# A change to a kernel

A Trainium2 kernel in raw Bass. Each change is traced through the code before it is run; then its result is given, and at the end why.

## The inputs

The reference program's inputs, by name, type and shape:

~~~text
x: float32 [32, 128, 128]
ctx_1024: float32 [32, 128, 128]
L0_xattn_Wi_w: float32 [8, 384]
L0_xattn_Wi_b: float32 [8]
L0_xattn_Wf_w: float32 [8, 384]
L0_xattn_Wf_b: float32 [8]
L0_xattn_gn_w: float32 [128]
L0_xattn_gn_b: float32 [128]
L0_ffn_gate_w: float32 [128, 8]
L0_ffn_w1: float32 [8, 128, 512]
L0_ffn_w2: float32 [8, 512, 128]
L1_xattn_w_q: float32 [128, 1024]
L1_xattn_w_k: float32 [128, 1024]
L1_xattn_w_v: float32 [128, 1024]
L1_xattn_w_o: float32 [1024, 128]
L1_ffn_Win: float32 [128, 64]
L1_ffn_bin_: float32 [64]
L1_ffn_W1: float32 [64, 16]
L1_ffn_b1: float32 [64, 16]
L1_ffn_W2: float32 [64, 16]
L1_ffn_b2: float32 [64]
L1_ffn_Wout: float32 [64, 128]
L1_ffn_bout: float32 [128]
~~~

## The kernel

This version passes the check below. Parts that the changes do not touch are left out, as marked.

~~~python
from contextlib import ExitStack
import concourse.bass as bass
from concourse import mybir
F32 = mybir.dt.float32
F32R = mybir.dt.float32r
BF16 = mybir.dt.bfloat16
U32 = mybir.dt.uint32
ALU = mybir.AluOpType
ACT = mybir.ActivationFunctionType
AX = mybir.AxisListType.X
P = 128
G = 4
T = G * P
H0, D0 = 8, 16
E0, F0 = 8, 512
FC = F0 // P
NU = E0 * FC
H1, D1 = 16, 64
HQ = 4
NK = (H1 // HQ) * G
MI = 8
ROW2 = 32
BIG = 1e30
UNIT_AT = [16, 18, 20, 22, 24, 26]
LAG = 3
HS_AT = {21: 0, 25: 1, 31: 2}
MLP_AT = 8
EPS = 1e-5
class Group:
    def __init__(self, base, off=0):
        self.base, self.off = base, off
    def count(self, per, n):
        return self.base * per + (self.off * per + n)
    def known(self):
        return isinstance(self.base, int)
    def shift(self, d):
        return Group(self.base, self.off + d)
class Signal:
    def __init__(self, sem, per):
        self.sem, self.per = sem, per
    def at(self, g, n=None):
        v = g.count(self.per, self.per if n is None else n)
        return max(v, 0) if isinstance(v, int) else v
class Chain:
    def __init__(self, signal, eng):
        self.s, self.eng = signal, eng
    def begin(self, g):
        self.g, self.n = g, 0
    def link(self, ins):
        self.n += 1
        ins.then_inc(self.s.sem, 1)
        self.eng.wait_ge(self.s.sem, self.s.at(self.g, self.n))
    def end(self):
        assert self.n == self.s.per, (self.n, self.s.per)
def build(nc, x, ctx_in, Wi_w, Wi_b, Wf_w, Wf_b, gn_w, gn_b, gate_w, w1, w2, w_q, w_k, w_v, w_o,
          Win, bin_, W1, b1, W2, b2, Wout, bout, out):
    NG = x.shape[0] // G
    x_g = x.rearrange("(g b) s d -> g s b d", b=G)
    c_g = ctx_in.rearrange("(g b) s d -> g s b d", b=G)
    out_g = out.rearrange("(g b) s d -> g s b d", b=G)
    with ExitStack() as es:
        def sb(name, shape, dt=F32):
            return es.enter_context(nc.sbuf_tensor(name, shape, dt))
        def sig(name, per):
            return Signal(es.enter_context(nc.semaphore(name)), per)
        bank = [es.enter_context(nc.psum_tensor(f"bank{i}", [P, T], F32)) for i in range(8)]
        UP = bank[0:3]
        YB = bank[3:5]
        TB = bank[5]
        XB = bank[6]
        HB = bank[7]
        PTB = [XB, UP[2]]
        KB = [[UP[1], UP[0], UP[2], UP[0]]] + [[UP[1], UP[0], TB, UP[2]]] * 3
        ident = sb("ident", [P, P])
        ident_bf = sb("ident_bf", [P, P], BF16)
        causal = sb("causal", [P, P], BF16)
        sel = sb("sel", [ROW2 * 2, 8, P], F32R)
        headmask = sb("headmask", [P, H0])
        expert_no = sb("expert_no", [P, G, E0])
        neg_half, eps_col = sb("neg_half", [P, 32]), sb("eps_col", [P, 32])
        spare = sb("spare", [1, 1])
        keep = sb("keep", [H0, T])
        drop = sb("drop", [H0, T])
        wg = sb("wg", [ROW2 * 2, 3 * P])
        wgx = sb("wgx", [P, ROW2 * 2])
        wgc = sb("wgc", [P, ROW2 * 2])
        gbias = sb("gbias", [ROW2 * 2, 1])
        gnw = sb("gnw", [P, P])
        gnb = sb("gnb", [P, P])
        wgate = sb("wgate", [P, E0])
        w1h, w1l = sb("w1h", [P, E0, F0], F32R), sb("w1l", [P, E0, F0], F32R)
        w2h, w2l = sb("w2h", [P, NU, P], F32R), sb("w2l", [P, NU, P], F32R)
        wqk_h, wqk_l = sb("wqk_h", [P, H1, P], F32R), sb("wqk_l", [P, H1, P], F32R)
        wvo_h, wvo_l = sb("wvo_h", [P, H1, P], F32R), sb("wvo_l", [P, H1, P], F32R)
        f_inh, f_inl = sb("f_inh", [P, MI * P], F32R), sb("f_inl", [P, MI * P], F32R)
        f_bias = sb("f_bias", [P, MI])
        f_out = sb("f_out", [P, MI, P])
        f_last = sb("f_last", [P, P])
        x0, c0 = sb("x0", [P, G, P]), sb("c0", [P, G, P])
        xh = sb("xh", [P, G, P])
        xhT, cT = sb("xhT", [P, G, P]), sb("cT", [P, G, P])
        caug = sb("caug", [P, G, H0, D0 + 1])
        irow, frow = sb("irow", [H0, T]), sb("frow", [H0, T])
        trow = sb("trow", [H0, T])
        acat = sb("acat", [P, T])
        mhl = sb("mhl", [ROW2 * 2, G, P], F32R)
        acol, emd = sb("acol", [P, G, H0]), sb("emd", [P, G, H0])
        work = sb("work", [P, 5632])
        qm = work[:, 0:2048].rearrange("p (n h i) -> p n h i", n=2, h=H0)
        ex = work[:, 2048:3072].rearrange("p (n h i) -> p n h i", n=2, h=4)
        pr = work[:, 3072:4608].rearrange("p (n h i) -> p n h i", n=3, h=HQ)
        pts = work[:, 4608:5632].rearrange("p (n h i) -> p n h i", n=2, h=HQ)
        hs = sb("hs", [P, G * H0, D0 + 1])
        hn = work[:, 512:1024].rearrange("p (r d) -> p r d", d=D0)
        hq = work[:, 2048:2560].rearrange("p (r d) -> p r d", d=D0)
        sm = sb("sm", [P, 8, 32])
        stats = [sm[:, 6:8, :].rearrange("p a r -> p (a r)")[:, 6 * G * i:6 * G * i + 6 * G].rearrange("p (b s) -> p b s", s=6)
                 for i in range(2)]
        mv = [sb(f"mv{i}", [P, G, 2]) for i in range(4)]
        rstd = [sb(f"rstd{i}", [P, 32 if i == 4 else G]) for i in range(5)]
        x1, x2, x3 = sb("x1", [P, G, P]), sb("x2", [P, G, P]), sb("x3", [P, G, P])
        xh2T = work[:, 0:512].rearrange("p (b d) -> p b d", b=G)
        x2h, x2l = sb("x2h", [P, T], F32R), sb("x2l", [P, T], F32R)
        logit = sb("logit", [P, G, E0])
        top = sb("top", [P, G, 8])
        topi = sb("topi", [P, G, 8], U32)
        topf = sb("topf", [P, G, 2])
        pe12 = sb("pe12", [P, 4, G])
        comb = sb("comb", [P, 3, G, E0])
        chl = sb("chl", [ROW2 * 2, T], F32R)
        cb = sb("cb", [P, 2, T])
        yacc = sb("yacc", [P, G, P])
        ytmp = sb("ytmp", [P, 2, T])
        uh = sb("uh", [P, HQ, T], F32R)
        ul = sb("ul", [P, HQ, T], F32R)
        cA = sb("cA", [P, G, P])
        cTh, cTl = sb("cTh", [P, G, P], F32R), sb("cTl", [P, G, P], F32R)
        xg = sb("xg", [P, G, P])
        x3h, x3l = sb("x3h", [P, G, P], F32R), sb("x3l", [P, G, P], F32R)
        vv = [cb[:, 0, :], cb[:, 1, :], ytmp[:, 0, :], ytmp[:, 1, :]]
        pm = sb("pm", [P, 3, 3, HQ])
        xh4h, xh4l = (t[:, :, :].rearrange("p b d -> p (b d)") for t in (x3h, x3l))
        fh = work[:, 4608:5632].rearrange("p (n t) -> p n t", n=2)
        res = sb("res", [P, G, P])
        x3b = res
        gate_in = es.enter_context(nc.semaphore("gate_in"))
        affine_in = es.enter_context(nc.semaphore("affine_in"))
        set_pool = es.enter_context(nc.semaphore("set_pool"))
        blank = es.enter_context(nc.semaphore("blank"))
        stage_in = [es.enter_context(nc.semaphore(f"stage_in{i}")) for i in range(6)]
        stage_hi = es.enter_context(nc.semaphore("stage_hi"))
        stage_lo = es.enter_context(nc.semaphore("stage_lo"))
        qk_in = es.enter_context(nc.semaphore("qk_in"))
        vo_in = es.enter_context(nc.semaphore("vo_in"))
        dve_first = es.enter_context(nc.semaphore("dve_first"))
        gates_folded = es.enter_context(nc.semaphore("gates_folded"))
        fold_in = es.enter_context(nc.semaphore("fold_in"))
        set_pe = es.enter_context(nc.semaphore("set_pe"))
        set_act = es.enter_context(nc.semaphore("set_act"))
        set_dve = es.enter_context(nc.semaphore("set_dve"))
        ffn_in = es.enter_context(nc.semaphore("ffn_in"))
        ffn_fold = es.enter_context(nc.semaphore("ffn_fold"))
        ffn_pe = es.enter_context(nc.semaphore("ffn_pe"))
        zeroed = es.enter_context(nc.semaphore("zeroed"))
        x_in, c_in, ca_in = sig("x_in", 16), sig("c_in", 16), sig("ca_in", 16)
        stored = sig("stored", 16)
        ln_var = [sig(f"ln_var{i}", 1) for i in range(5)]
        ln_rstd = [sig(f"ln_rstd{i}", 4 if i == 4 else 1) for i in range(5)]
        dve_ln = [sig(f"dve_ln{i}", 1) for i in range(4)]
        pool_ln = [sig(f"pool_ln{i}", 1) for i in range(5)]
        xh1_ready, xh1_turned, xhT_ready = sig("xh1_ready", 1), sig("xh1_turned", 1), sig("xhT_ready", 1)
        c_turned, cT_ready, caug_ready = sig("c_turned", 1), sig("cT_ready", 1), sig("caug_ready", 1)
# ... lines 173 to 188 left out
        cb_done, cb_ready = sig("cb_done", E0), sig("cb_ready", E0)
# ... lines 190 to 201 left out
        xh4_ready, xh4_turned, xh4h_ready = sig("xh4_ready", 1), sig("xh4_turned", 1), sig("xh4h_ready", 1)
        xh4l_ready = sig("xh4l_ready", 1)
        fu_done, fh_ready, fd_done = sig("fu_done", MI), sig("fh_ready", MI), sig("fd_done", MI)
        res_ready = sig("res_ready", 1)
# ... lines 206 to 216 left out
        JB = [YB[0], YB[1], UP[2], HB]
# ... lines 218 to 220 left out
        def joined(t, q):
            return t[:, :, :].rearrange("p (i two) d -> p two i d", two=2)[:, q % 2, 4 * (q // 2):4 * (q // 2) + 4]
        def expert_part(e, w1_, w2_):
            if e % 2 == 0:
                return w1_[:, e // 2, :]
            return w2_[:, FC * (e // 2):FC * (e // 2) + FC, :].rearrange("p c d -> p (c d)")
        block = es.enter_context(nc.Block())
        def pick(v, g):
            if g.known():
                return v[g.base + g.off]
            return v[bass.ds(g.base + g.off, 1)].rearrange("o s b d -> (o s) b d")
        def load(sp, signal, dst, src, g):
            sp.dma_start(dst[:, :, :], pick(src, g)).then_inc(signal.sem, 16)
        def store(sp, g):
            sp.dma_start(pick(out_g, g), res[:, :, :]).then_inc(stored.sem, 16)
        def run(body, prologue, epilogue, eng):
            prologue()
            body(Group(0), True, False)
            with eng.Fori(1, NG - 1) as g:
                body(Group(g), True, True)
            body(Group(NG - 1), False, True)
            epilogue(Group(NG - 1))
        @block.sync
        def _(sp):
# ... lines 245 to 285 left out
            def finish(g):
                sp.wait_ge(res_ready.sem, res_ready.at(g))
                store(sp, g)
            def body(g, more, prev):
                if more:
                    sp.wait_ge(x1_ready.sem, x1_ready.at(g))
                    load(sp, x_in, x0, x_g, g.shift(1))
                    sp.wait_ge(caug_ready.sem, caug_ready.at(g))
                    sp.wait_ge(c_turned.sem, c_turned.at(g))
                    load(sp, c_in, c0, c_g, g.shift(1))
                sp.wait_ge(ca_turned.sem, ca_turned.at(g.shift(-1)))
                load(sp, ca_in, cA, c_g, g)
                if prev:
                    finish(g.shift(-1))
            run(body, lambda: None, finish, sp)
            sp.wait_ge(stored.sem, stored.at(Group(NG - 1)))
        @block.gpsimd
        def _(pool):
# ... lines 304 to 328 left out
            def rsqrt(i, g, var):
                n = var.shape[-1]
                r = rstd[i][:, 0:n]
                pool.wait_ge(ln_var[i].sem, ln_var[i].at(g))
                gp.tensor_tensor(r, var, eps_col[:, 0:n], ALU.add).then_inc(pool_ln[i].sem, 1)
                pool.wait_ge(pool_ln[i].sem, pool_ln[i].at(g))
                gp.tensor_tensor(r, r, neg_half[:, 0:n], ALU.pow).then_inc(ln_rstd[i].sem, 1)
            def masked_queries(g, b):
                if b == 0:
                    pool.wait_ge(xhT_ready.sem, xhT_ready.at(g))
                if b >= 2:
                    pool.wait_ge(s_done.sem, s_done.at(g, 2 * (b - 2) + 2))
                else:
                    pool.wait_ge(s_done.sem, s_done.at(g.shift(-1)))
                gp.tensor_tensor(qm[:, b % 2], xhT[:, b, :].unsqueeze(1).to_broadcast([P, H0, P]),
                                 headmask[:, :].unsqueeze(2).to_broadcast([P, H0, P]),
                                 ALU.mult).then_inc(qm_ready.sem, 1)
            def head_rstd(g, part):
                if part == 0:
                    pool.wait_ge(ln_var[4].sem, ln_var[4].at(g))
                    gp.tensor_tensor(rstd[4][:], sm[:, 5, :], eps_col[:], ALU.add).then_inc(pool_ln[4].sem, 1)
                    pool.wait_ge(pool_ln[4].sem, pool_ln[4].at(g))
                r = rstd[4][:, 8 * part:8 * part + 8]
                gp.tensor_tensor(r, r, neg_half[:, 0:8], ALU.pow).then_inc(ln_rstd[4].sem, 1)
            hb = hn[:].rearrange("p (b h) d -> p b (h d)", b=G)
            row = lambda t: t[:, :].unsqueeze(1).to_broadcast([P, G, P])
            def affine(g):
                pool.wait_ge(hn_scaled.sem, hn_scaled.at(g.shift(-1)))
                gp.tensor_tensor(hb, hb, row(gnw), ALU.mult).then_inc(pool_gn.sem, 1)
                pool.wait_ge(pool_gn.sem, pool_gn.at(g.shift(-1), 1))
                gp.tensor_tensor(hb, hb, row(gnb), ALU.add).then_inc(pool_gn.sem, 1)
            def residual0(g):
                pool.wait_ge(pool_gn.sem, pool_gn.at(g.shift(-1), 2))
                pool.wait_ge(x2_ready.sem, x2_ready.at(g.shift(-1)))
                gp.tensor_tensor(x1[:], hb, x0[:], ALU.add).then_inc(x1_ready.sem, 1)
            def expert_sum(g, e):
                pool.wait_ge(ymul.sem, ymul.at(g, e + 1))
                if e >= 2:
                    pool.wait_ge(yadd.sem, yadd.at(g, e - 1))
                gp.tensor_tensor(yacc[:, :, :].rearrange("p b d -> p (b d)"),
                                 yacc[:, :, :].rearrange("p b d -> p (b d)"), ytmp[:, e % 2, :],
                                 ALU.add).then_inc(yadd.sem, 1)
            def experts(g, more):
                n = g.shift(1)
                if more:
                    rsqrt(0, n, mv[0][:, :, 1])
                    masked_queries(n, 0)
                expert_sum(g, 1)
                if more:
                    masked_queries(n, 1)
                for e in range(2, E0 - 1):
                    expert_sum(g, e)
                    if more and e in (3, 4):
                        masked_queries(n, e - 1)
            def attention(g, more):
# ... lines 384 to 403 left out
                gp.tensor_tensor(x3b[:], x3[:], f_last[:, :].unsqueeze(1).to_broadcast([P, G, P]),
                                 ALU.add).then_inc(x3b_ready.sem, 1)
            def body(g, more, prev):
                experts(g, more)
                attention(g, more)
            def prologue():
                g = Group(0)
                rsqrt(0, g, mv[0][:, :, 1])
                pool.wait_ge(set_pe, n_joined(2, 3))
                for b in range(G):
                    masked_queries(g, b)
                for part in range(4):
                    head_rstd(g, part)
                rsqrt(1, g, mv[1][:, :, 1])
            run(body, prologue, lambda g: None, pool)
        @block.scalar
        def _(act):
            sc = nc.scalar
            act.preload_act_table_set("natural_log_exp_and_others")
            def turned_weights(w, half):
                act.wait_ge(set_pe, n_turned(w, half))
                dst = wT[:, 1024 * (w % 2) + 512 * half:1024 * (w % 2) + 512 * half + 512]
                sc.activation(dst, UP[half][:, :], ACT.Copy).then_inc(set_act, 1)
            def joined_high(w, q):
                act.wait_ge(set_pe, n_joined(w, q))
                sc.activation(joined(wqk_h if w == 1 else wvo_h, q), JB[q][:, :].rearrange("p (i d) -> p i d", i=4),
                              ACT.Copy, scale=D1 ** -0.5 if w == 1 else 1.0).then_inc(set_act, 1)
            def expert_high(e):
                act.wait_ge(stage_in[e % 6], 16 * (e // 6 + 1))
                sc.activation(expert_part(e, w1h, w2h), stage[e % 6], ACT.Copy).then_inc(stage_hi, 1)
            flat = lambda t: t[:].rearrange("p b d -> p (b d)")
            def queries(g):
                act.wait_ge(xh1_turned.sem, xh1_turned.at(g))
                act.wait_ge(s_done.sem, s_done.at(g.shift(-1)))
                sc.activation(flat(xhT), TB[:, :], ACT.Copy).then_inc(xhT_ready.sem, 1)
            def contexts(g):
                act.wait_ge(c_turned.sem, c_turned.at(g))
                act.wait_ge(h_done.sem, h_done.at(g.shift(-1)))
                sc.activation(flat(cT), TB[:, :], ACT.Copy).then_inc(cT_ready.sem, 1)
                sc.activation(caug[:, :, :, 0:D0], c0[:, :, :].rearrange("p b (h d) -> p b h d", h=H0),
                              ACT.Copy).then_inc(caug_ready.sem, 1)
            def gates(g):
                act.wait_ge(gates_done.sem, gates_done.at(g))
                act.wait_ge(dve_rows.sem, dve_rows.at(g.shift(-1)))
                sc.activation(frow[:], TB[ROW2:ROW2 + H0, :], ACT.Identity,
                              bias=gbias[ROW2:ROW2 + H0, :]).then_inc(act_gates.sem, 1)
                sc.activation(irow[:], TB[0:H0, :], ACT.Identity, bias=gbias[0:H0, :]).then_inc(gates_read.sem, 1)
            def softplus(g):
                act.wait_ge(act_gates.sem, act_gates.at(g, 1))
                sc.activation(trow[:], frow[:], ACT.Abs).then_inc(act_gates.sem, 1)
                act.wait_ge(act_gates.sem, act_gates.at(g, 2))
                sc.activation(trow[:], trow[:], ACT.Exp, scale=-1.0).then_inc(act_gates.sem, 1)
                act.wait_ge(act_gates.sem, act_gates.at(g, 3))
                sc.activation(trow[:], trow[:], ACT.Ln, bias=1.0).then_inc(softplus_ready.sem, 1)
            def columns(g):
                act.wait_ge(acat_turned.sem, acat_turned.at(g))
                act.wait_ge(x1_ready.sem, x1_ready.at(g.shift(-1)))
                tb = TB[:, :].rearrange("p (b r) -> p b r", b=G)
                sc.activation(acol[:], tb[:, :, 0:H0], ACT.Copy)
                sc.activation(emd[:], tb[:, :, ROW2:ROW2 + H0], ACT.Exp, scale=-1.0).then_inc(acol_ready.sem, 1)
            def decayed(g, k):
                act.wait_ge(e_added.sem, e_added.at(g, k + 1))
                sc.activation(ex[:, k % 2], ex[:, k % 2], ACT.Exp).then_inc(e_exp.sem, 1)
            def head_outputs(g, b):
                act.wait_ge(h_done.sem, h_done.at(g, 2 * b + 2))
                sc.activation(hs[:, H0 * b:H0 * b + H0, :].rearrange("p h d -> p (h d)"),
                              HB[:, 0:H0 * (D0 + 1)], ACT.Copy).then_inc(hs_ready.sem, 1)
            def tokens2(g):
                act.wait_ge(xh2_turned.sem, xh2_turned.at(g))
                sc.activation(flat(xh2T), TB[:, :], ACT.Copy).then_inc(xh2T_ready.sem, 1)
            def logits(g):
                act.wait_ge(logits_done.sem, logits_done.at(g))
                sc.activation(logit[:].rearrange("p b e -> p (b e)"), TB[:, 0:G * E0], ACT.Copy).then_inc(logits_read.sem, 1)
            def top_weight(g):
                act.wait_ge(top_diff.sem, top_diff.at(g))
                sc.activation(pe12[:, 1, :], pe12[:, 0, :], ACT.Exp).then_inc(top_exp.sem, 1)
            def tokens4(g):
                act.wait_ge(xh4_turned.sem, xh4_turned.at(g))
                sc.activation(xh4h, TB[:, :], ACT.Copy).then_inc(xh4h_ready.sem, 1)
            def mlp_inner(g, c, bank=XB):
                act.wait_ge(fu_done.sem, fu_done.at(g, c + 1))
                if c >= 2:
                    act.wait_ge(fd_done.sem, fd_done.at(g, c - 1))
                sc.activation(fh[:, c % 2, :], bank[:, :], ACT.Relu,
                              bias=f_bias[:, c:c + 1]).then_inc(fh_ready.sem, 1)
            def inner_high(g, u):
                act.wait_ge(up_done.sem, up_done.at(g, u + 1))
                if u >= 4:
                    act.wait_ge(down_done.sem, down_done.at(g, u - 3))
                sc.activation(uh[:, u % 4, :], UP[u % 3][:, :], ACT.Relu).then_inc(hh_ready.sem, 1)
            def experts(g, more, prev):
                n, p = g.shift(1), g.shift(-1)
                for u in range(NU):
# ... lines 497 to 499 left out
                    if u % FC == 1:
# ... lines 501 to 505 left out
                        sc.activation(cb[:, e % 2, :], TB[:, :], ACT.Copy).then_inc(cb_ready.sem, 1)
                    if prev:
                        if u == 7:
                            tokens4(p)
                        if MLP_AT <= u < MLP_AT + MI:
                            mlp_inner(p, u - MLP_AT)
                    if more:
                        if u == 8:
# ... lines 514 to 520 left out
                        elif u == 15:
                            columns(n)
                        if u - 1 in UNIT_AT:
                            decayed(n, UNIT_AT.index(u - 1))
                        if u == 31:
                            decayed(n, 6)
                        if u in HS_AT:
                            head_outputs(n, HS_AT[u])
                    if u == 30:
                        act.wait_ge(ca_turned.sem, ca_turned.at(g))
                        sc.activation(flat(cTh), TB[:, :], ACT.Copy).then_inc(cth_ready.sem, 1)
            def attention(g, more):
                n = g.shift(1)
                def key_side(h):
                    act.wait_ge(u_done.sem, u_done.at(g, h + 1))
                    sc.activation(uh[:, h % HQ, :], KB[h // HQ][h % HQ][:, :], ACT.Copy).then_inc(uh_ready.sem, 1)
                def exponentials(k):
                    act.wait_ge(a_max.sem, a_max.at(g, k + 1))
                    if k >= 3:
                        act.wait_ge(pt_done.sem, pt_done.at(g, k - 2))
                    for i in range(HQ):
                        last = sc.activation(pr[:, k % 3, i, :], YB[k % 2][:, P * i:P * i + P], ACT.Exp,
                                             bias=pm[:, k % 3, 0, i:i + 1], accum_out=pm[:, k % 3, 1, i:i + 1])
                    last.then_inc(p_exp.sem, 1)
                def turned(k):
                    act.wait_ge(pt_done.sem, pt_done.at(g, k + 1))
                    if k >= 2:
                        act.wait_ge(pv_done.sem, pv_done.at(g, k - 1))
                    sc.activation(pts[:, k % 2].rearrange("p h i -> p (h i)"), PTB[k % 2][:, :],
                                  ACT.Copy).then_inc(pts_ready.sem, 1)
                def values(k):
                    act.wait_ge(v_done.sem, v_done.at(g, k + 1))
                    sc.activation(vv[k % 4], UP[1][:, :],
                                  ACT.Copy).then_inc(v_ready.sem, 1)
# ... lines 555 to 562 left out
                for k in range(NK + LAG):
                    next_q = k % HQ == HQ - 1 and k < NK - 1
                    if k >= LAG:
                        turned(k - LAG)
# ... lines 567 to 571 left out
                    if more:
# ... lines 573 to 580 left out
                        elif k == NK + 1:
                            inner_high(n, 0)
            def body(g, more, prev):
                experts(g, more, prev)
                attention(g, more)
            def prologue():
# ... lines 587 to 609 left out
                for k in range(2 * G + 1):
                    if k < 2 * G:
                        decayed(g, k)
                        expert_high(8 + k)
                    if k >= 2 and k % 2 == 0:
                        head_outputs(g, k // 2 - 1)
                tokens2(g)
# ... lines 617 to 619 left out
            def epilogue(g):
                tokens4(g)
                for c in range(MI):
                    mlp_inner(g, c, (XB, UP[0])[c % 2])
            run(body, prologue, epilogue, act)
        @block.vector
        def _(dve):
# ... lines 627 to 629 left out
            def joined_low(w, q):
                dve.wait_ge(set_act, n_joined(w, q))
                hi, lo = (wqk_h, wqk_l) if w == 1 else (wvo_h, wvo_l)
                v.scalar_tensor_tensor(joined(lo, q), JB[q][:, :].rearrange("p (i d) -> p i d", i=4),
                                       D1 ** -0.5 if w == 1 else 1.0, joined(hi, q),
                                       ALU.mult, ALU.subtract).then_inc(set_dve, 1)
            def expert_low(e):
                dve.wait_ge(stage_hi, e + 1)
                v.tensor_tensor(expert_part(e, w1l, w2l), stage[e % 6], expert_part(e, w1h, w2h),
                                ALU.subtract).then_inc(stage_lo, 1)
# ... lines 640 to 661 left out
            def moments(i, g, src):
                ch = ln_chain[i]
                ch.begin(g)
                for b in range(G):
                    last = v.bn_stats(stats[i % 2][:, b, :], src[:, b, :])
                ch.link(last)
                v.memset(spare[:, :], 0.0)
                for b in range(G):
                    last = v.bn_aggr(mv[i][:, b, :], stats[i % 2][:, b, :])
                last.then_inc(ln_var[i].sem, 1)
            def normalise(i, g, src, dst, ready):
                dve.wait_ge(ln_rstd[i].sem, ln_rstd[i].at(g))
                for b in range(G):
                    last = v.tensor_scalar(dst[:, b, :], src[:, b, :], mv[i][:, b, 0:1],
                                           rstd[i][:, b:b + 1], ALU.subtract, ALU.mult)
                last.then_inc(ready.sem, 1)
            def moments0(g):
                dve.wait_ge(x_in.sem, x_in.at(g))
                moments(0, g, x0)
            def normalise0(g):
                dve.wait_ge(xh2_turned.sem, xh2_turned.at(g.shift(-1)))
                normalise(0, g, x0, xh, xh1_ready)
# ... lines 684 to 701 left out
            def decay(g, k, bank=XB):
                b, hf = k // 2, k % 2
                if k == 0:
                    dve.wait_ge(acol_ready.sem, acol_ready.at(g))
                dve.wait_ge(d_done.sem, d_done.at(g, k + 1))
                dve.wait_ge(h_done.sem, h_done.at(g, k - 1))
                v.tensor_tensor(ex[:, k % 2], bank[:, :].rearrange("p (h i) -> p h i", h=4),
                                acol[:, b, 4 * hf:4 * hf + 4].unsqueeze(2).to_broadcast([P, 4, P]),
                                ALU.add).then_inc(e_added.sem, 1)
            def weigh(g, k, bank=XB):
                dve.wait_ge(s_done.sem, s_done.at(g, k + 1))
                dve.wait_ge(e_exp.sem, e_exp.at(g, k + 1))
                v.tensor_tensor(ex[:, k % 2], bank[:, :].rearrange("p (h i) -> p h i", h=4),
                                ex[:, k % 2], ALU.mult).then_inc(c_done.sem, 1)
            def head_norm(g, part):
                R = G * H0
# ... lines 718 to 750 left out
            def moments1(g):
                dve.wait_ge(x1_ready.sem, x1_ready.at(g))
                moments(1, g, x1)
            def normalise1(g):
                dve.wait_ge(xh1_turned.sem, xh1_turned.at(g))
                normalise(1, g, x1, xh, xh2_ready)
            def split_tokens(g):
                dve.wait_ge(xh2T_ready.sem, xh2T_ready.at(g))
                dve.wait_ge(up_done.sem, up_done.at(g.shift(-1)))
                v.tensor_copy(x2h[:], flat(xh2T)).then_inc(dve_split.sem, 1)
                dve.wait_ge(dve_split.sem, dve_split.at(g))
                v.tensor_tensor(x2l[:], flat(xh2T), x2h[:], ALU.subtract).then_inc(x2hl_ready.sem, 1)
# ... lines 763 to 789 left out
            def expert_rows(g):
                dve.wait_ge(comb_turned.sem, comb_turned.at(g))
                dve.wait_ge(cb_done.sem, cb_done.at(g.shift(-1)))
                v.tensor_copy(chl[0:E0, :], TB[0:E0, :]).then_inc(dve_chl.sem, 1)
                dve.wait_ge(dve_chl.sem, dve_chl.at(g))
                v.tensor_tensor(chl[ROW2:ROW2 + E0, :], TB[0:E0, :], chl[0:E0, :],
                                ALU.subtract).then_inc(chl_ready.sem, 1)
            def residual3(g):
                dve.wait_ge(pv_done.sem, pv_done.at(g))
                v.tensor_tensor(flat(x3), HB[:, :], flat(x2), ALU.add).then_inc(x3_ready.sem, 1)
            def moments3(g):
                dve.wait_ge(x3_ready.sem, x3_ready.at(g))
                moments(3, g, x3)
            def normalise3(g):
                dve.wait_ge(xh3_turned.sem, xh3_turned.at(g))
                normalise(3, g, x3, xg, xh4_ready)
            def tokens4(g):
                dve.wait_ge(xh4h_ready.sem, xh4h_ready.at(g))
                v.tensor_tensor(xh4l, TB[:, :], xh4h, ALU.subtract).then_inc(xh4l_ready.sem, 1)
            def result(g):
                dve.wait_ge(fd_done.sem, fd_done.at(g))
                dve.wait_ge(x3b_ready.sem, x3b_ready.at(g))
                v.tensor_tensor(flat(res), HB[:, :], flat(x3b), ALU.add).then_inc(res_ready.sem, 1)
            def experts(g, more, prev):
                n, p = g.shift(1), g.shift(-1)
                def scale_out(e):
# ... lines 816 to 827 left out
                for u in range(NU):
                    dve.wait_ge(hh_ready.sem, hh_ready.at(g, u + 1))
                    v.scalar_tensor_tensor(ul[:, u % 4, :], UP[u % 3][:, :], 0.0, uh[:, u % 4, :],
                                           ALU.max, ALU.subtract).then_inc(hl_ready.sem, 1)
                    if u % FC == FC - 1 and u > FC:
                        scale_out(u // FC - 1)
                    if prev:
                        if u == 1:
                            residual3(p)
# ... lines 837 to 840 left out
                        elif u == 7:
                            tokens4(p)
                        elif u == MLP_AT + MI + 1:
                            result(p)
                    if more:
# ... lines 846 to 849 left out
                        elif 12 <= u <= 14:
                            gate_rows(n, u - 12)
                        if u - 1 in UNIT_AT:
                            weigh(n, UNIT_AT.index(u - 1))
                        if u in UNIT_AT:
                            decay(n, UNIT_AT.index(u))
                    if more and u == 30:
                        decay(n, 6)
                    if u == 30:
# ... lines 859 to 864 left out
            def attention(g, more):
                n = g.shift(1)
                def key_side(h):
                    dve.wait_ge(uh_ready.sem, uh_ready.at(g, h + 1))
                    v.tensor_tensor(ul[:, h % HQ, :], KB[h // HQ][h % HQ][:, :], uh[:, h % HQ, :],
                                    ALU.subtract).then_inc(ul_ready.sem, 1)
                def row_max(k):
                    s = YB[k % 2][:, :].rearrange("p (h j) -> p h j", h=HQ)
                    dve.wait_ge(a_done.sem, a_done.at(g, k + 1))
                    if k >= 3:
                        dve.wait_ge(p_exp.sem, p_exp.at(g, k - 2))
                    v.reduce_max(pm[:, k % 3, 0, :], s, AX, negate=True).then_inc(a_max.sem, 1)
                def values(k):
                    dve.wait_ge(v_done.sem, v_done.at(g, k + 1))
                    if k >= 4:
                        dve.wait_ge(pv_done.sem, pv_done.at(g, k - 3))
                    v.tensor_copy(vv[k % 4], UP[1][:, :]).then_inc(v_ready.sem, 1)
                def row_scale(k):
                    dve.wait_ge(p_exp.sem, p_exp.at(g, k + 1))
                    v.reciprocal(pm[:, k % 3, 2, :], pm[:, k % 3, 1, :]).then_inc(r_ready.sem, 1)
# ... lines 885 to 902 left out
                for k in range(NK + 1):
                    next_q = k % HQ == HQ - 1 and k < NK - 1
                    if k < NK:
                        row_max(k)
# ... lines 907 to 913 left out
                    if more:
# ... lines 915 to 928 left out
                        elif k == 16:
                            expert_rows(n)
            def body(g, more, prev):
                experts(g, more, prev)
                attention(g, more)
            def prologue():
# ... lines 935 to 966 left out
                    expert_low(8 + k)
                    weigh(g, k, (UP[0], UP[1])[k % 2])
                for part in range(3):
                    head_norm(g, part)
                fold_mlp()
                dve.wait_ge(ffn_pe, 1)
                v.tensor_tensor(f_last[:], UP[2][:, 0:P], bout_row, ALU.add).then_inc(ffn_fold, 1)
                dve.wait_ge(affine_in, 16 * 3)
                for b in range(G):
                    finish_heads(g, b)
                moments1(g)
                normalise1(g)
                split_tokens(g)
                choose(g, 0)
                choose(g, 1)
                expert_rows(g)
            def epilogue(g):
                residual3(g)
                moments3(g)
                normalise3(g)
                tokens4(g)
                result(g)
            run(body, prologue, epilogue, dve)
        @block.tensor
        def _(pe):
            def split(o, lh, ll, rh, rl, start, stop):
                pe.matmul(o, lh, rh, start=start, stop=False)
                pe.matmul(o, lh, rl, start=False, stop=False)
                return pe.matmul(o, ll, rh, start=False, stop=stop)
            def turn(src, signal):
                for b in range(G):
                    last = pe.transpose(TB[:, P * b:P * b + P], src[:, b, :], ident[:])
                last.then_inc(signal.sem, 1)
            def turn_gates():
                pe.wait_ge(gates_folded, 1)
                pe.wait_ge(set_pool, 2)
                pe.transpose(TB[:, 0:64], wg[:, 0:P], ident[0:64, 0:64])
                pe.transpose(TB[:, 64:128], wg[:, P:2 * P], ident[0:64, 0:64]).then_inc(set_pe, 1)
            def turn_weights(w, half):
                if w < 2:
                    pe.wait_ge(qk_in, 16 * 2)
                else:
                    pe.wait_ge(vo_in, 16 * 3)
                if w:
                    pe.wait_ge(set_act, n_turned(w - 1, half))
                for i in range(4):
                    col = 512 * half + P * i
                    last = pe.transpose(UP[half][:, P * i:P * i + P], proj_s[w][:, col:col + P], ident[:])
                last.then_inc(set_pe, 1)
            def join(w, q):
                pe.wait_ge(set_act, n_turned(w, 1))
                if w == 2:
                    pe.wait_ge(set_dve, n_low(1, q))
                par, lo = q % 2, 4 * (q // 2)
                rows = slice(64 * par, 64 * par + 64)
                for i in range(4):
                    c = lo + i
                    if w == 1:
                        lhs = wT[rows, 1024 + P * c:1024 + P * c + P]
                        rhs = wT[rows, P * c:P * c + P]
                    else:
                        lhs = wT[rows, P * c:P * c + P]
                        rhs = wo_s[c // 4][rows, c % 4, :]
                    last = pe.matmul(JB[q][:, P * i:P * i + P], lhs, rhs, start=True, stop=True)
                last.then_inc(set_pe, 1)
            flat = lambda t: t[:].rearrange("p b d -> p (b d)")
            def gates(g):
                pe.wait_ge(cT_ready.sem, cT_ready.at(g))
                pe.matmul(TB[0:64, :], wgx[:], flat(xhT), start=True, stop=False)
                pe.matmul(TB[0:64, :], wgc[:], flat(cT), start=False, stop=True).then_inc(gates_done.sem, 1)
            def turn_rows(g):
                pe.wait_ge(acat_ready.sem, acat_ready.at(g))
                for b in range(G):
                    last = pe.transpose(TB[:, P * b:P * b + P], acat[:, P * b:P * b + P], ident[:])
                last.then_inc(acat_turned.sem, 1)
            def decay(g, k, bank=XB):
                b, hf = k // 2, k % 2
                if k == 0:
                    pe.wait_ge(dve_rows.sem, dve_rows.at(g))
                pe.matmul(bank[:, :], ident_bf[:], causal[:, :].unsqueeze(1).to_broadcast([P, 4, P]),
                          start=True, stop=True)
                for i in range(4):
                    last = pe.matmul(bank[:, P * i:P * i + P], sel[:, 4 * hf + i, :], mhl[:, b, :],
                                     start=False, stop=True, skip_group_check=True)
                last.then_inc(d_done.sem, 1)
            def scores0(g, k, bank=XB):
                b, hf = k // 2, k % 2
                pe.wait_ge(qm_ready.sem, qm_ready.at(g, b + 1))
                pe.matmul(bank[:, :], cT[:, b, :], qm[:, b % 2, 4 * hf:4 * hf + 4, :].rearrange("p h i -> p (h i)"),
                          start=True, stop=True).then_inc(s_done.sem, 1)
            def decay_after(g, k):
                pe.wait_ge(c_done.sem, c_done.at(g, k))
                decay(g, k)
            def scores_after(g, k):
                pe.wait_ge(e_added.sem, e_added.at(g, k + 1))
                scores0(g, k)
            def outputs(g, k):
                b, hf = k // 2, k % 2
                pe.wait_ge(c_done.sem, c_done.at(g, k + 1))
                pe.wait_ge(caug_ready.sem, caug_ready.at(g))
                if hf == 0:
                    pe.wait_ge(hs_ready.sem, hs_ready.at(g, b))
                for i in range(4):
                    h = 4 * hf + i
                    last = pe.matmul(HB[:, h * (D0 + 1):(h + 1) * (D0 + 1)], ex[:, k % 2, i, :],
                                     caug[:, b, h, :], start=True, stop=True)
                last.then_inc(h_done.sem, 1)
            def logits(g):
                pe.wait_ge(xh2T_ready.sem, xh2T_ready.at(g))
                for b in range(G):
                    last = pe.matmul(TB[:, E0 * b:E0 * b + E0], xh2T[:, b, :], wgate[:], start=True, stop=True)
                last.then_inc(logits_done.sem, 1)
            def turn_choice(g):
                pe.wait_ge(logits_read.sem, logits_read.at(g))
                pe.wait_ge(comb_ready.sem, comb_ready.at(g))
                for b in range(G):
                    last = pe.transpose(TB[0:E0, P * b:P * b + P], comb[:, 2, b, :], ident[:])
                last.then_inc(comb_turned.sem, 1)
            def inner(g, c, bank=XB, alone=True):
                if c == 0:
                    pe.wait_ge(xh4l_ready.sem, xh4l_ready.at(g))
                elif alone:
                    pe.wait_ge(fh_ready.sem, fh_ready.at(g, c))
                cols = slice(P * c, P * c + P)
                split(bank[:, :], f_inh[:, cols], f_inl[:, cols], xh4h, xh4l, True, True).then_inc(fu_done.sem, 1)
            def outer(g, c):
                pe.wait_ge(fh_ready.sem, fh_ready.at(g, c + 1))
                for b in range(G):
                    last = pe.matmul(HB[:, P * b:P * b + P], fh[:, c % 2, P * b:P * b + P], f_out[:, c, :],
                                     start=(c == 0 and b == 0), stop=(c == MI - 1), skip_group_check=True)
                last.then_inc(fd_done.sem, 1)
            def up(g, u):
                e, c = u // FC, u % FC
                if u >= 3:
                    pe.wait_ge(hl_ready.sem, hl_ready.at(g, u - 2))
                cols = slice(P * c, P * c + P)
                split(UP[u % 3][:, :], w1h[:, e, cols], w1l[:, e, cols], x2h[:], x2l[:],
                      True, True).then_inc(up_done.sem, 1)
            def experts(g, more, prev):
                n, p = g.shift(1), g.shift(-1)
                def spread(e):
                    if e == 0:
                        pe.wait_ge(chl_ready.sem, chl_ready.at(g))
                    else:
                        pe.wait_ge(cb_ready.sem, cb_ready.at(g, e))
                    if more and e == 2:
                        pe.wait_ge(xhT_ready.sem, xhT_ready.at(n))
                    elif more and e == 3:
                        pe.wait_ge(gates_read.sem, gates_read.at(n))
                        pe.wait_ge(act_gates.sem, act_gates.at(n, 1))
                    elif more and e == 4:
                        pe.wait_ge(acol_ready.sem, acol_ready.at(n))
                    pe.matmul(TB[:, :], sel[:, e, :], chl[:, :], start=True, stop=True).then_inc(cb_done.sem, 1)
                def down(u):
                    e, c = u // FC, u % FC
                    pe.wait_ge(hl_ready.sem, hl_ready.at(g, u + 1))
                    if c == 0 and e >= 2:
                        pe.wait_ge(ymul.sem, ymul.at(g, e - 1))
                    split(YB[e % 2][:, :], w2h[:, u, :], w2l[:, u, :], uh[:, u % 4, :], ul[:, u % 4, :],
                          c == 0, c == FC - 1).then_inc(down_done.sem, 1)
                for u in range(NU + 3):
                    if 3 <= u < NU:
                        up(g, u)
                    if u < NU and u % FC == 1:
                        spread(u // FC)
                    if u >= 3:
                        down(u - 3)
                    if prev:
                        if u == 7:
                            pe.wait_ge(xh4_ready.sem, xh4_ready.at(p))
                            pe.wait_ge(cb_ready.sem, cb_ready.at(g, 2))
                            turn(xg, xh4_turned)
                        if MLP_AT <= u < MLP_AT + MI:
                            inner(p, u - MLP_AT)
                        if MLP_AT < u <= MLP_AT + MI:
                            outer(p, u - MLP_AT - 1)
                    if more:
                        if u == 8:
                            pe.wait_ge(xh1_ready.sem, xh1_ready.at(n))
                            if prev:
                                pe.wait_ge(xh4l_ready.sem, xh4l_ready.at(p))
                            else:
                                pe.wait_ge(cb_ready.sem, cb_ready.at(g, 2))
                            turn(xh, xh1_turned)
                        elif u == 9:
                            pe.wait_ge(c_in.sem, c_in.at(n))
                            pe.wait_ge(cb_ready.sem, cb_ready.at(g, 3))
                            turn(c0, c_turned)
                        elif u == 10:
                            gates(n)
                        elif u == 15:
                            pe.wait_ge(cb_ready.sem, cb_ready.at(g, 4))
                            turn_rows(n)
                        if u in UNIT_AT:
                            k = UNIT_AT.index(u)
                            if k == 0 and prev:
                                pe.wait_ge(fh_ready.sem, fh_ready.at(p))
                            decay_after(n, k)
                            if k == 1 and prev:
                                pe.wait_ge(res_ready.sem, res_ready.at(p))
                            if k:
                                outputs(n, k - 1)
                        if u - 1 in UNIT_AT:
                            scores_after(n, UNIT_AT.index(u - 1))
                    if more and u == 30:
                        decay_after(n, 6)
                        outputs(n, 5)
                    if u == 30:
                        pe.wait_ge(ca_in.sem, ca_in.at(g))
                        pe.wait_ge(cb_ready.sem, cb_ready.at(g, E0))
                        turn(cA, ca_turned)
            def attention(g, more, prev):
                n = g.shift(1)
                def key_side(h):
                    if h == 0:
                        pe.wait_ge(ctl_ready.sem, ctl_ready.at(g))
                        pe.wait_ge(hl_ready.sem, hl_ready.at(g))
                    elif h == HQ - 1:
                        pe.wait_ge(ul_ready.sem, ul_ready.at(g, 2))
                    elif h >= HQ and h % HQ == 0:
                        pe.wait_ge(v_ready.sem, v_ready.at(g, h))
                    elif h >= HQ and h % HQ == HQ - 1:
                        pe.wait_ge(pts_ready.sem, pts_ready.at(g, h - 2 * HQ + 1))
                    split(KB[h // HQ][h % HQ][:, :], wqk_h[:, h, :], wqk_l[:, h, :], flat(cTh), flat(cTl),
                          True, True).then_inc(u_done.sem, 1)
                def scores(k):
                    q, b = k // G, k % G
                    if k == 0:
                        pe.wait_ge(x3l_ready.sem, x3l_ready.at(g))
                    if b == 0:
                        pe.wait_ge(ul_ready.sem, ul_ready.at(g, HQ * (q + 1)))
                    if k == 1:
                        pe.wait_ge(ymul.sem, ymul.at(g))
                    if k >= 2:
                        pe.wait_ge(p_exp.sem, p_exp.at(g, k - 1))
                    cols = slice(P * b, P * b + P)
                    split(YB[k % 2][:, :].rearrange("p (h j) -> p h j", h=HQ), x3h[:, b, :], x3l[:, b, :],
                          uh[:, :, cols], ul[:, :, cols], True, True).then_inc(a_done.sem, 1)
                def values(k):
                    q, b = k // G, k % G
                    if k:
                        pe.wait_ge(v_ready.sem, v_ready.at(g, k))
                    if k == 0:
                        pe.wait_ge(ul_ready.sem, ul_ready.at(g, 1))
                    elif k % HQ == 0:
                        pe.wait_ge(ul_ready.sem, ul_ready.at(g, k + 1))
                    cols = slice(HQ * q, HQ * q + HQ)
                    split(UP[1][:, :].rearrange("p (h j) -> p h j", h=HQ), cTh[:, b, :], cTl[:, b, :],
                          wvo_h[:, cols, :], wvo_l[:, cols, :], True, True).then_inc(v_done.sem, 1)
                def turn_probs(k):
                    pe.wait_ge(p_ready.sem, p_ready.at(g, k + 1))
                    if k >= 2:
                        pe.wait_ge(pts_ready.sem, pts_ready.at(g, k - 1))
                    if k % HQ == 1:
                        pe.wait_ge(ul_ready.sem, ul_ready.at(g, min(HQ * (k // HQ + 2), H1)))
                    for i in range(HQ):
                        last = pe.transpose(PTB[k % 2][:, P * i:P * i + P], pr[:, k % 3, i, :], ident[:])
                    last.then_inc(pt_done.sem, 1)
                def weighted(k):
                    q, b = k // G, k % G
                    if k == 0 and more:
                        pe.wait_ge(hs_ready.sem, hs_ready.at(n))
                    elif k == 0 and prev:
                        pe.wait_ge(res_ready.sem, res_ready.at(g.shift(-1)))
                    pe.wait_ge(pts_ready.sem, pts_ready.at(g, k + 1))
                    pe.wait_ge(v_ready.sem, v_ready.at(g, k + 1))
                    for i in range(HQ):
                        last = pe.matmul(HB[:, P * b:P * b + P], pts[:, k % 2, i, :], vv[k % 4][:, P * i:P * i + P],
                                         start=(k == 0 and i == 0), stop=(q == 3 and i == HQ - 1),
                                         skip_group_check=True)
                    last.then_inc(pv_done.sem, 1)
                key_side(0)
                key_side(1)
                if more:
                    scores_after(n, 6)
                pe.wait_ge(yadd.sem, yadd.at(g))
                turn(yacc, y_turned)
                key_side(2)
                if more:
                    decay_after(n, 7)
                key_side(3)
                values(0)
                if more:
                    outputs(n, 6)
                    scores_after(n, 7)
                values(1)
                pe.wait_ge(x2_ready.sem, x2_ready.at(g))
                pe.wait_ge(xh3_ready.sem, xh3_ready.at(g))
                turn(xg, xh3_turned)
                if more:
                    outputs(n, 7)
                for k in range(NK + LAG):
                    next_q = k % HQ == HQ - 1 and k < NK - 1
                    if LAG <= k < NK + LAG - 1:
                        turn_probs(k - LAG)
# ... lines 1262 to 1279 left out
                    if more:
# ... lines 1281 to 1288 left out
                        elif k == NK + 2:
                            up(n, 2)
            def body(g, more, prev):
                experts(g, more, prev)
                attention(g, more, prev)
            def prologue():
                g = Group(0)
# ... lines 1296 to 1337 left out
            def epilogue(g):
                pe.wait_ge(xh4_ready.sem, xh4_ready.at(g))
                turn(xg, xh4_turned)
                for c in range(MI + 1):
                    if c < MI:
                        if c >= 2:
                            pe.wait_ge(fh_ready.sem, fh_ready.at(g, c - 1))
                        inner(g, c, (XB, UP[0])[c % 2], alone=False)
                    if c >= 1:
                        outer(g, c - 1)
            run(body, prologue, epilogue, pe)
_INS = ['x', 'ctx_1024', 'L0_xattn_Wi_w', 'L0_xattn_Wi_b', 'L0_xattn_Wf_w', 'L0_xattn_Wf_b', 'L0_xattn_gn_w',
# ... lines 1350 to 1352 left out
def kernel(**inputs):
# ... lines 1354 to 1359 left out
    for name in _INS:
        a = _np.ascontiguousarray(inputs[name])
        arrays[f"in_{name}_dram"] = a
        args.append(nc.dram_tensor(f"in_{name}_dram", a.shape, _mybir.dt.from_np(a.dtype), kind="ExternalInput").ap())
    shape = arrays["in_x_dram"].shape
    args.append(nc.dram_tensor("out_0_dram", shape, _mybir.dt.float32, kind="ExternalOutput").ap())
# ... lines 1366 to 1369 left out
~~~

## The check

Each version is built for the chip and then run in the instruction-level simulator with its race detector on. The run must end, and the outputs must be finite and agree with the reference within bounds. A version can fail by a data race, a semaphore race, a deadlock, NaN or inf, wrong values, a read of memory that it has not written, or a refusal by the build. The simulator fills memory that was never written with NaN and refuses most reads of bytes that still belong to an earlier tile.

## Change 1, to the kernel above

~~~diff
--- before.py
+++ after.py
@@ -21,10 +21,10 @@
 MI = 8
 ROW2 = 32
 BIG = 1e30
-UNIT_AT = [16, 18, 20, 22, 24, 26]
+UNIT_AT = [17, 19, 21, 23, 25, 27]
 LAG = 3
-HS_AT = {21: 0, 25: 1, 31: 2}
-MLP_AT = 8
+HS_AT = {22: 0, 26: 1, 31: 2}
+MLP_AT = 9
 EPS = 1e-5
 class Group:
     def __init__(self, base, off=0):
~~~

### Trace

1. One hunk, three constants.
- `UNIT_AT` becomes 17, 19, 21, 23, 25, 27: decay/scores/outputs on XB, HB, `ex`, `qm`; `d_done`, `s_done`, `e_added`, `e_exp`, `c_done`, `h_done`.
- `HS_AT` moves b=0 to u=22 and b=1 to u=26; b=2 stays at 31: HB, `hs`, `hs_ready`.
- `MLP_AT` 9: `inner`/`mlp_inner` at u=9..16, `outer` at u=10..17, `result` at u=18: XB, HB, `fh`, `res`.

2. New schedule, middle trip (more and prev).
- PE: `decay_after(n,k)` at 17+2k, `outputs(n,k-1)` at the same u, `scores_after(n,k)` at 18+2k (k=0..5); fixed decay 6 and outputs 5 at u=30.
- DVE: `decay` at 17+2k, `weigh` at 18+2k; decay 6 at 30.
- ACT: `decayed` at 18+2k; `decayed(n,6)` at 31.
The last shifted items fall at u=28, ahead of the fixed ones at 30, so the count order k=0..6 holds on each engine.

3. XB between the MLP and decay 0. `inner(p,7)` at u=16; ACT `mlp_inner(p,7)` at u=16. PE at u=17 issues `outer(p,7)`, then `pe.wait_ge(fh_ready.sem, fh_ready.at(p))` (all 8), then decay 0. The last XB read is complete by then. Inside the MLP, `elif alone: wait fh_ready c` shifts with c.

4. HB handed from MLP to outputs. `result(p)` at DVE u=18 waits for `fd_done` full, given at PE u=17. PE at u=19, k=1: `res_ready.at(p)` comes before `outputs(n,0)`. Is there a cycle? DVE u=18 needs `hh_ready` 19, which needs `up(18)`, issued at PE u=18, before u=19. None. First HB write `outer(p,0)` at u=10 follows `xh4l_ready.at(p)`, which DVE gives after `residual3(p)`; it is only later now.

5. `head_outputs`. b=0 at ACT u=22 waits `h_done` 2 = outputs 1 at PE u=21; outputs 2 at PE u=23 waits `hs_ready` 1. b=1 at ACT 26 waits outputs 3 (PE 25); outputs 4 at PE 27 waits `hs_ready` 2. ACT u=22 and 26 need only `up_done` 23 and 27, issued earlier. b=2 at 31 waits outputs 5 at PE 30, unchanged.

6. Decay 6 at PE u=30 waits `c_done` 6 = `weigh(n,5)` at DVE u=28, which waits scores 5 (PE 28) and `e_exp` 6 (ACT 28). DVE decay 6 waits `h_done` 5 = outputs 4 at PE 27. All earlier.

7. Parity change against `spread(e)` at u=4e+1 and the ACT copy to `cb` at the same u. Decays now share u=17, 21, 25 with spread 4, 5, 6. PE u=17: up, `spread(4)` (waits `acol_ready`, ACT u=15), down(14), outer, decay 0. The ACT copy at 17 needs `cb_done` 5 from the same PE step, before any new wait. Its other waits (lines 501 to 505) are left out. TB is not touched by the shifted items.

8. TB in u=8..10. `inner(p,0)` now sits at u=9 after `spread(2)`. Does the TB overwrite lose the `xh4l_ready` wait that inner 0 gave? At u=8: `if prev: pe.wait_ge(xh4l_ready...)` before `turn(xh, ...)`. That line closes it. ACT lines 514 to 520 are left out.

9. Pool cycle. `masked_queries(n,2)` follows `expert_sum(g,3)` and waits `s_done` 2 = scores 1 at PE u=20. `expert_sum(3)` needs `ymul` 4, from `scale_out(3)` at DVE u=19; its waits are left out. Scores 4 at PE 26 needs `qm_ready` 3: met. `masked_queries(n,3)` follows `expert_sum(4)` (`scale_out(4)`, DVE u=23) and waits `s_done` 4 = scores 3 at PE u=24. `expert_sum(5)` stands behind it; `ytmp[:,1]` is next written by `scale_out(7)`, long after. `scale_out(5)` at DVE 27 reuses the slot of e=3, summed after u=19; `scale_out(6)` at 31 needs sum 4, behind query 2 (PE 20). PE u=20 and 24 need nothing from those.

10. DVE/PE interleave at a scale_out step. DVE u=19: `hh_ready` 20, `scale_out(3)` needs down(15) from PE u=18, then decay 1 waits `d_done` 2 from PE 19. PE 19: `down(16)` waits `ymul` 3 (DVE 15), decay waits `c_done` 1 (DVE 18: scores 0 at PE 18, after `e_added` 1 at DVE 17). At DVE 18 `result` precedes `weigh`; both depend on PE ≤18. u=23 and 27 run alike.

11. `work` aliases. `fh` (4608:5632) shares with `pts`, used in attention; `fh` ends at u=17. `qm` and `ex` keep their waits, indexed by k. `res`/`x3b` and the store hang on `res_ready`, one step later. `xh4h/l` alias `x3h/l`, rewritten in attention, after inner 7.

12. First trip (prev false): MLP absent, decay 0 waits `c_done.at(n,0)` and `dve_rows` (DVE 12..14). Last trip (more false): MLP only, `weighted(0)` waits `res_ready`. Epilogue uses no changed constant.

13. All three groups move together by one step, and each wait finds its producer earlier. The riskiest access is `outputs(n,0)` writing HB at u=19, closed by `pe.wait_ge(res_ready.sem, res_ready.at(p))`. Residual risk lies in the left-out lines. A pass is expected.

Verdict before the run: it passes the check (chance of passing: 88 in 100).

### Result

The version failed with a data race.

~~~text
PsumBankConflict: PSUM bank conflict (core 0): Activation READ(bank5) and the earlier PE WRITE(bank5) both use PSUM bank 5, partitions 0-31, and nothing orders them: the earlier instruction is PE instruction #4710 and engine Activation is only synchronized with PE instructions through #4700.
Prior Instruction I-5857 :  PE Matmult wait:S[cb_ready]>=58 out=[dt.float32@bank5_set:[[512, 128], [1, 512]]] in=[dt.float32r@chl_set:[[512, 64], [1, 512]], dt.float32r@sel_set+256:[[1024, 64], [1, 128]]] start_tensor_calc=True stop_tensor_calc=True tile_size=(64, 128) tile_position=(0, 0)  update:S[cb_done]++1
Current Instruction I-1575 : ACT Activation wait:S[xh4_turned]>=7 out=[dt.float32r@x3h_set:[[512, 128], [1, 512]]] in=[dt.float32@bank5_set:[[512, 128], [1, 512]], 0, 1, 0] func=ActivationFunctionType.Copy  update:S[xh4h_ready]++1
~~~

## Trying a fix

The message sets the Activation read of bank 5 in `tokens4` (`xh4_turned` >= 7, so p = 6) against the PE write waiting `cb_ready` >= 58 = 8*7+2: `spread(2)` of trip 7. That is the trip with `more` false, since every `Fori` trip passes true. PE turns `xg` into TB at u=7 and writes TB again at u=9. With `MLP_AT = 8`, `inner(p, 0)` at u=8 waited for `xh4l_ready` first; with 9 it stands after `spread(2)` in the same step. Step 8 relies on the wait beside `turn(xh, xh1_turned)`, but that sits under `if more`. The copy's `cb_ready` 2 comes from u=5, before `tokens4`. A repair must hold `spread(2)` until ACT and DVE have read TB. A wait inside `spread` keeps all three shifted constants. No other printed TB write loses a wait.

~~~diff
--- before.py
+++ after.py
@@ -1110,4 +1110,6 @@
                     else:
                         pe.wait_ge(cb_ready.sem, cb_ready.at(g, e))
+                    if prev and e == 2:
+                        pe.wait_ge(xh4l_ready.sem, xh4l_ready.at(p))
                     if more and e == 2:
                         pe.wait_ge(xhT_ready.sem, xhT_ready.at(n))
~~~

`xh4l_ready` follows the DVE read of TB, which itself waited for `xh4h_ready` from the ACT read, so one wait orders both before `spread(2)`. The producers stand at u=7 and need only `up(7)` and the turn of `xg`, both issued earlier on PE, so no cycle appears. With `more` true the wait repeats one at u=8. No count changes. The remaining risk is a later fault in the last trip, which the stopped run did not reach. Chance of passing: 93 in 100.

The patched version passed the check.

The run confirms that ordering `spread(2)` after `xh4l_ready` removes the race; the patched version was not run on a chip. The patch cures the fault and gives up no part of the change. With `more` true its wait repeats the one at `u == 8`; moving that one out of `if more:` would serve too. The forecast's "need only `up(7)` and the turn of `xg`" is false: DVE `tokens4(p)` stands behind the `hh_ready` 8 wait, and `inner_high(g, 7)`, which gives that count, also waits `down_done` 4, from PE u=6.

## Why change 1 failed

Before the change, the `xh4l_ready` wait inside `inner(p, 0)` protected `TB` on each trip with `prev` true, because PE issued it one step ahead of `spread(2)`. PE's `hl_ready` 7 wait in `up(g, 9)` covers only DVE's work of u=6.

The rule stands in the Trainium skill's "PSUM — Partial Sum Buffer": two engines must not use one bank and quadrant unordered; a collision raises an error and gives readers wrong data. A chip is exposed too, and a late read would take `spread(2)`'s output as tokens (not run).

The trace in hindsight. Step 8 asked the right question and closed it wrongly with "That line closes it." It assumed that the line runs whenever `prev` holds. `body(Group(NG - 1), False, True)` skips it, while `turn(xg, xh4_turned)`, both `tokens4(p)` and `spread(2)` still run.

Step 12 visited that trip ("Last trip (more false): MLP only") but checked only `weighted(0)` on HB. Listing PE's waits there, from the u=7 transpose up to `spread(2)`, gives `cb_ready` and `hl_ready` only, none following `tokens4`.

Step 7's "TB is not touched by the shifted items" holds for data only: the wait inside `inner` guarded `TB`. Step 13's "All three groups move together" overlooked that `spread` and the u=7 transpose stayed fixed. Its "Residual risk lies in the left-out lines" was false too: the lines that decide the race are all printed. Step 5's "need only `up_done` 23 and 27" is false as well, though harmless: `inner_high(g, 22)` and `inner_high(g, 26)` also wait `down_done` 19 and 23, from PE u=21 and 25. The trace named no second fault, and the patched version showed none.

To carry over. When a schedule constant moves a block past a fixed instruction on the same engine, list what its waits also guarded. Check any substitute wait against its enclosing conditions in each kind of trip: those of the loop and the peeled first and last.
